# A change to a kernel

A Trainium2 kernel in raw Bass. Each change is traced through the code before it is run; then its result is given, and at the end why.

## The inputs

From the reference program:

~~~python
kernel_name = 'mk_gnn_resnorm_d4_gnn_r8_968a6b'
~~~

The reference program's inputs, by name, type and shape:

~~~text
x: float32 [6250, 64]
src: int32 [200000]
dst: int32 [200000]
edge_attr_16: float32 [200000, 16]
edge_type_16: int32 [200000]
edge_weight: float32 [200000]
L0_gnn_W: float32 [16, 64, 64]
L2_gnn_W1: float32 [64, 64]
L2_gnn_b1: float32 [64]
L2_gnn_W2: float32 [64, 64]
L2_gnn_b2: float32 [64]
L3_gnn_ew1: float32 [145, 128]
L3_gnn_eb1: float32 [128]
L3_gnn_ew2: float32 [128, 128]
L3_gnn_eb2: float32 [128]
L3_gnn_nw1: float32 [192, 128]
L3_gnn_nb1: float32 [128]
L3_gnn_nw2: float32 [128, 64]
L3_gnn_nb2: float32 [64]
~~~

## The kernel

This version passes the check below. Parts that the changes do not touch are left out, as marked.

~~~python
from contextlib import ExitStack
import concourse.bass as bass
from concourse import mybir
N, E, F, H, A, RELS = 6250, 200000, 64, 128, 16, 16
P = 128
NT = -(-N // P)
NP = NT * P
CH = 56
NCH = -(-E // (P * CH))
KT = NCH * CH
EP = KT * P
GR = 4
# ... lines 13 to 32 left out
TILE_GROUPS = [list(range(t, min(t + GR, NT))) for t in range(0, NT, GR)]
def gnn_kernel(nc, x, src, dst, etype, src_t, dst_t, attr_t, attr_rows, rel_w, gcn_w, bias_rows, ew1, we, ew2, hid_b,
               eb2_rows, nw1x, nw1a, nw2, out):
    f32, bf16, i32 = mybir.dt.float32, mybir.dt.bfloat16, mybir.dt.int32
    ALU, ACT, AX = mybir.AluOpType, mybir.ActivationFunctionType, mybir.AxisListType
    ds = bass.ds
    ctx = ExitStack()
    with ctx, nc.allow_non_contiguous_dma(reason="columns of the edge lists"):
        def sb(name, shape, dt=f32):
            return ctx.enter_context(nc.sbuf_tensor(name, shape, dt))
        def sem(name):
            return ctx.enter_context(nc.semaphore(name))
        def rows(col):
            return bass.IndirectOffsetOnAxis(ap=col, axis=0)
        rel_table = nc.dram_tensor("rel_table", [NP * RELS, F], f32).ap()
# ... lines 48 to 61 left out
        keys = nc.dram_tensor("keys", [EP + 4 * P, 2], f32).ap()
# ... lines 63 to 68 left out
        cross = sb("cross", [P, NP])
        xt = sb("xt", [P, NP])
        X = sb("X", [P, NT, F])
        node = sb("node", [P, 3 * NT * F])
        S1, S2, S3 = (node[:, i * NT * F:(i + 1) * NT * F].rearrange("p (t f) -> p t f", f=F) for i in range(3))
        gbuf = [sb(f"gbuf{u}", [P, CH * F]) for u in range(2)]
        rbuf = [sb(f"rbuf{u}", [P, CH * F]) for u in range(2)]
        G, R = ([b[:, :].rearrange("p (k f) -> p k f", f=F) for b in bufs] for bufs in (gbuf, rbuf))
        GE, QE = ([b[:, :].rearrange("p (k h) -> p k h", h=H) for b in bufs] for bufs in (gbuf, rbuf))
        get_rows = sb("get_rows", [P, 2, CH], i32)
        put_rows = sb("put_rows", [P, 2, CE], i32)
        ident = sb("ident", [P, P])
        before = sb("before", [P, P], bf16)
# ... lines 82 to 95 left out
        deg, has, inv, dinv, tmp, tot, mean, var = (sb(n, [P, NT]) for n in ("deg", "has", "inv", "dinv", "tmp", "tot", "mean", "var"))
# ... lines 97 to 109 left out
        win_hl = node[:, NP:NP + KT].bitcast(bf16).rearrange("p (a k) -> p a k", a=2)
        place_off = node[:, NP + KT:NP + 2 * KT]
# ... lines 112 to 115 left out
        key_slot = sb("key_slot", [P, 4, WT, 2 * WJ])
        key_rel = sb("key_rel", [P, WT, WJ])
        irregular = sb("irregular", [P, 1], i32)
        shuffled = sb("shuffled", [P, 1], i32)
# ... lines 120 to 126 stand in the diff
        begun = sem("begun")
        def wait_counts(eng, *waits):
            counts = [n if isinstance(n, int) else eng.to_reg(n) for _, n in waits]
            eng.wait_ge(begun, 1)
# ... lines 131 to 138 left out
        class Chain:
            def __init__(self):
                self.sem, self.n = sem("dve_chain"), 0
            def link(self, ins):
                self.n += 1
# ... lines 144 to 152 stand in the diff
            falls = rbuf[1][:, 0:KT]
            block = nc.Block()
            with block:
                @block.sync
                def _(sp):
                    sp.dma_start(dst_i, dst).then_inc(loaded, 16)
                    sp.dma_start(src_i[:, :], src).then_inc(loaded, 16)
                    sp.dma_start(typ_i, etype).then_inc(loaded, 16)
                    sp.dma_start(X[:, :, :], x.rearrange("(t p) f -> p t f", p=P)).then_inc(loaded, 16)
                    sp.wait_ge(preset, 1)
                    sp.dma_start(near_dst[1:P, 0:1], dst[0:P - 1, KT - 1:KT]).then_inc(near, 16)
                    sp.wait_ge(loaded, 16 * 4)
                @block.scalar
                def _(act):
                    for a, b in ((cross[0:F, 0:RELS * F], rel_w), (gcn_s[:, :, :], gcn_w), (bias_s[:, :, :], bias_rows),
                                 (eb2_s[:, :], eb2_rows), (ew1_s[:, :], ew1), (we_s[:, :], we), (ew2_s[:, :], ew2),
                                 (hid_s[:, :], hid_b), (nw1x_s[:, :], nw1x), (nw1a_s[:, :], nw1a), (nw2_s[:, :], nw2)):
                        act.dma_start(a, b).then_inc(weights, 16)
                    act.wait_ge(weights, 16 * 11)
# ... lines 172 to 195 left out
                def _(dve):
                    dve.wait_ge(made, 2)
                    nc.vector.tensor_copy(count_bf[:, :], count_i[:, :])
                    nc.vector.tensor_copy(dump[:, :], dump_i[:, :])
                    dve.wait_ge(weights, 16 * 11)
                    nc.vector.tensor_scalar(we_s[0:1, :], we_s[0:1, :], 1.0 / CUTOFF, None, ALU.mult)
                    dve.wait_ge(loaded, 16 * 4)
                    nc.vector.tensor_tensor(falls[:, 1:KT], dst_i[:, 1:KT], dst_i[:, 0:KT - 1], ALU.is_lt)
                    dve.wait_ge(near, 16)
                    ch.link(nc.vector.tensor_tensor(falls[:, 0:1], dst_i[:, 0:1], near_dst[:, 0:1], ALU.is_lt))
                    nc.vector.tensor_reduce(tmp[:, 0:1], falls, AX.X, ALU.max).then_inc(flagged, 1)
                    dve.wait_ge(summed, 1)
                    nc.vector.tensor_scalar(shuffled[:, :], PS[0][:, 0:1], 1.0, None, ALU.min)
                @block.tensor
                def _(pe):
                    pe.wait_ge(made, 2)
                    pe.wait_ge(flagged, 1)
                    nc.tensor.matmul(PS[0][:, 0:1], ones[:, :], tmp[:, 0:1], start=True, stop=True).then_inc(summed, 1)
        def order_edges():
            srt_in, init, row_in, row_used, idx, cur_in, made, put, totals, table_in, pre, start_out = (
                sem(f"o_{n}") for n in ("srt", "init", "row", "row_used", "idx", "cur", "made", "put", "totals",
                                        "table_in", "pre", "start_out"))
            rec_in, relaid, chain, idx2, cur2, made2 = (
                sem(f"o_{n}") for n in ("rec_in", "relaid", "chain", "idx2", "cur2", "made2"))
            moved = [sem(f"o_moved{a}") for a in range(4)]
# ... lines 221 to 234 left out
            with block:
# ... lines 236 to 271 left out
                def _(pool):
                    flag = pool.value_load(shuffled[0:1, 0:1], min_val=0, max_val=1)
                    with pool.If(flag != 0):
                        pool.wait_ge(init, 16)
                        def count_step(k, first):
                            nc.gpsimd.tensor_copy(at, dst_i[:, ds(k, 1)]).then_inc(idx, 1)
                            waits = [(idx, k + 1)]
                            if not first:
                                waits.append((put, k * 16))
# ... lines 281 to 283 left out
                            nc.gpsimd.indirect_dma_start(cursor, rows(target), count, None).then_inc(put, 16)
                        steps(pool, count_step)
                        pool.wait_ge(start_out, 16)
                        def move_step(k, first):
# ... lines 288 to 296 left out
                            for a, (to, of) in enumerate(((by_dst["dst"], v_dst), (by_dst["src"], v_src),
                                                          (by_dst["type"], v_typ), (by_dst_rows, rec))):
                                nc.gpsimd.indirect_dma_start(to, rows(place), of, None).then_inc(moved[a], 16)
                        steps(pool, move_step)
                        for a in range(4):
                            pool.wait_ge(moved[a], 16 * KT)
# ... lines 303 to 305 left out
                def _(dve):
                    flag = dve.value_load(shuffled[0:1, 0:1], min_val=0, max_val=1)
                    with dve.If(flag != 0):
                        def count_step(k, first):
                            done = [0]
                            def link(ins):
                                done[0] += 1
                                ins.then_inc(chain, 1)
                                dve.wait_ge(chain, k * LINKS + done[0])
# ... lines 315 to 331 left out
                        nc.vector.tensor_copy(tot[:, :], PS[1][:, 0:NT]).then_inc(row_used, 1)
                        dve.wait_ge(row_used, KT + 1)
                        nc.vector.tensor_tensor_scan(tmp[:, :], ones[:, 0:NT], tot[:, :], 0.0, ALU.mult, ALU.add).then_inc(row_used, 1)
                        dve.wait_ge(row_used, KT + 2)
                        nc.vector.tensor_tensor(tmp[:, :], tmp[:, :], tot[:, :], ALU.subtract).then_inc(row_used, 1)
                        dve.wait_ge(row_used, KT + 3)
                        nc.vector.tensor_tensor(tmp[:, :], tmp[:, :], PS[0][:, 0:NT], ALU.add).then_inc(pre, 1)
                        dve.wait_ge(pre, 1)
                        nc.vector.tensor_tensor(tmp[:, :], tmp[:, :], deg[:, :], ALU.subtract).then_inc(pre, 1)
                        def place_step(k, first):
# ... lines 342 to 345 left out
                            nc.vector.tensor_tensor(place, begin, rank[:, ds(k, 1)], ALU.add).then_inc(made2, 1)
                        steps(dve, place_step)
                    with dve.Else():
                        nc.vector.memset(tot[:, :], 0.0)
                @block.tensor
                def _(pe):
                    flag = pe.value_load(shuffled[0:1, 0:1], min_val=0, max_val=1)
                    with pe.If(flag != 0):
                        pe.wait_ge(table_in, 16)
                        nc.tensor.matmul(PS[0][:, 0:NT], upto[:, :], deg[:, :], start=True, stop=True)
# ... lines 356 to 367 stand in the diff
                @block.sync
                def _(sp):
                    sp.wait_ge(preset, 1)
                    sp.dma_start(near_dst[1:P, 0:1], dst_i[0:P - 1, KT - 1:KT]).then_inc(near, 16)
                    sp.dma_start(near_dst[0:P - 1, 1:2], dst_i[1:P, 0:1]).then_inc(near, 16)
                    sp.wait_ge(split, 2)
# ... lines 374 to 380 stand in the diff
                    for a, mask in enumerate((~127, 127)):
                        ch.link(nc.vector.tensor_scalar(part_i, srt_i, mask, None, ALU.bitwise_and))
                        ch.link(nc.vector.tensor_copy(srt_bf[:, a, :], part_i))
                    nc.vector.tensor_scalar(row_idx[:, :], src_i[:, :], float(RELS), None, ALU.mult).then_inc(split, 2)
                    dve.wait_ge(split, 2)
                    nc.vector.tensor_tensor(same[:, 1:KT], dst_i[:, 1:KT], dst_i[:, 0:KT - 1], ALU.is_equal)
# ... lines 387 to 389 left out
                    ch.link(nc.vector.tensor_copy(dst_tile[:, :], part_i))
                    ch.link(nc.vector.tensor_scalar(part_i, dst_i, P - 1, None, ALU.bitwise_and))
                    ch.link(nc.vector.tensor_scalar(place_off, part_i, -1.0, 0.5, ALU.mult, ALU.add))
# ... lines 393 to 399 stand in the diff
                    ch.link(nc.vector.tensor_scalar(part_i, src_i[:, :], P - 1, None, ALU.bitwise_and))
                    nc.vector.tensor_copy(pair[:, :, 1], part_i).then_inc(split, 1)
                    dve.wait_ge(split, 3)
                    nc.vector.tensor_copy(last_dst[:, :], dst_i[:, KT - 1:KT])
                    nc.vector.tensor_copy(first_dst[:, :], dst_i[:, 0:1])
# ... lines 405 to 463 stand in the diff
                return
            value = eng.value_load(flag[0:1, 0:1], min_val=0, max_val=1)
            with eng.If(value != 0):
# ... lines 467 to 469 left out
        idx_ready, gathered, scanned, stored = (
            [sem(f"{n}{u}") for u in range(2)] for n in ("idx_ready", "gathered", "scanned", "stored"))
        def gather_pass(l, table, index, flag=None):
            past = l * (NCH // 2)
            block = nc.Block()
            with block:
                @block.gpsimd
                def _(pool):
                    def chunk(i, u, c, first):
# ... lines 479 to 481 left out
                        nc.gpsimd.tensor_copy(get_rows[:, u, :], index[:, ds(c * CH, CH)]).then_inc(idx_ready[u], 1)
# ... lines 483 to 511 left out
                def _(sp):
                    def chunk(i, u, c, first):
# ... lines 514 to 516 left out
                        sp.dma_start(sums[l][:, ds(c * CH, CH), :], R[u]).then_inc(stored[u], 16)
# ... lines 518 to 715 left out
        def act_counts(act, i, u, c):
            for h in range(2):
# ... lines 718 to 720 left out
                for w in range(WT):
                    if batch_at(h, w) is not None:
                        act_degrees(act, c, u, batch_at(h, w), False)
                    act.wait_ge(win_used, t * WT + (w + 5))
                    nc.scalar.copy(
                        tile_counts[h].rearrange("p (s d) -> p d s", d=P)[:, w * WN:(w + 1) * WN, :],
                        PS[w % 4][:, 0:WC].rearrange("p (d s) -> p d s", s=NT)).then_inc(win_taken, 1)
                wait_counts(act, (win_taken, t * WT + (WT + 4)))
                act.dma_start(counts[ds(t, 1), :, :].rearrange("o p n -> (o p) n"), tile_counts[h]).then_inc(counts_out[h], 16)
        def collect(l, flag=None):
            banks = [list(range(t, min(t + 8, NT))) for t in range(0, NT, 8)]
            block = nc.Block()
            with block:
                @block.gpsimd
                def _(pool):
                    by_edge = sums[l].rearrange("p k f -> (p k) f")
                    def body():
                        for t in range(NT):
                            nc.gpsimd.indirect_dma_start(S1[:, t, :], None, by_edge, rows(end_row[:, t:t + 1])).then_inc(fetched, 16)
                    only_if(pool, flag, body)
                @block.tensor
                def _(pe):
                    def body():
                        for b, tiles in enumerate(banks):
                            for j, t in enumerate(tiles):
                                ins = nc.tensor.matmul(PS[b][:, j * F:(j + 1) * F], cross[:, t * P:(t + 1) * P],
                                                       R[1][:, CH - 1, :], start=True, stop=True)
                        ins.then_inc(carried, 1)
                    only_if(pe, flag, body)
                @block.vector
                def _(dve):
                    def body():
                        dve.wait_ge(fetched, 16 * NT * (l + 1))
                        nc.vector.tensor_tensor(S1, S1, over_f(has), ALU.mult).then_inc(masked, 1)
                        dve.wait_ge(masked, l + 1)
# ... lines 756 to 766 stand in the diff
            parts = xt[:, 0:NT * PARTS * F // 2].bitcast(bf16).rearrange("p (t a f) -> p t a f", a=PARTS, f=F)
            rest = node[:, 2 * NT * F:3 * NT * F].rearrange("p (t f) -> p t f", f=F)
            bufs = [b[:, 0:NP // 2].bitcast(bf16) for b in gbuf + rbuf]
            def in_fours(eng, body):
# ... lines 771 to 783 left out
            with block:
                @block.sync
                def _(sp):
                    def tile(i, s, t, first):
                        if not first:
                            wait_counts(sp, (product_ps, t + (before_t - 3)))
                        sp.dma_start(bufs[s], counts[ds(t, 1), :, :].rearrange("o p n -> (o p) n")).then_inc(tile_in[s], 16)
                    unless(sp, lambda: in_fours(sp, tile))
                @block.tensor
                def _(pe):
                    def tile(i, s, t, first):
                        past = turn * (NT // 4 + (s == 0))
                        pe.wait_ge(tile_in[s], i * 16 + 16 * (past + 1))
                        if not first:
                            pe.wait_ge(product_sb, t + (before_t - 3))
# ... lines 799 to 803 left out
                    def body():
                        pe.wait_ge(parted, 5 * (turn + 1))
# ... lines 806 to 808 left out
                def _(dve):
                    def tile(i, s, t, first):
                        dve.wait_ge(product_ps, t + (before_t + 1))
# ... lines 812 to 817 stand in the diff
                        for n, (to, of, less) in enumerate(steps):
                            if less is None:
                                ins = nc.vector.tensor_copy(to, of)
                            else:
# ... lines 822 to 827 stand in the diff
            cum_sb, doubled, deg_sb, prefix, root, rooted, over, overs = (
                sem(n) for n in ("cum_sb", "doubled", "deg_sb", "prefix", "root", "rooted", "over", "overs"))
            steps = gbuf[0][:, 0:P]
            block = nc.Block()
            with block:
                @block.tensor
                def _(pe):
                    pe.wait_ge(cum_sb, 2)
                    nc.tensor.matmul(PS[3][:, 0:NT], steps, tot[:, :], start=True, stop=True).then_inc(doubled, 1)
                    pe.wait_ge(deg_sb, 1)
                    nc.tensor.matmul(PS[0][:, 0:NT], upto[:, :], deg[:, :], start=True, stop=True)
                    nc.tensor.matmul(PS[1][:, 0:NT], ones[:, :], deg[:, :], start=True, stop=True).then_inc(prefix, 1)
                    pe.wait_ge(over, 1)
                    nc.tensor.matmul(PS[2][:, 0:1], ones[:, :], mean[:, 0:1], start=True, stop=True).then_inc(overs, 1)
                @block.scalar
                def _(act):
                    act.wait_ge(root, 1)
                    nc.scalar.activation(tmp[:, :], tmp[:, :], ACT.Sqrt).then_inc(rooted, 1)
                @block.vector
                def _(dve):
                    nc.vector.tensor_tensor(steps[:, 1:P], ident[:, 1:P], ident[:, 0:P - 1], ALU.subtract)
                    nc.vector.tensor_tensor(steps[:, 0:1], ident[:, 0:1], ident[:, P - 1:P], ALU.add).then_inc(cum_sb, 1)
                    nc.vector.tensor_scalar(tot[:, :], PS[7][:, 0:NT], 0.5, None, ALU.mult).then_inc(cum_sb, 1)
                    dve.wait_ge(doubled, 1)
                    nc.vector.tensor_copy(deg[:, :], PS[3][:, 0:NT]).then_inc(deg_sb, 1)
# ... lines 853 to 856 left out
                    nc.vector.tensor_scalar(tmp[:, :], deg[:, :], 1.0, None, ALU.add).then_inc(root, 1)
# ... lines 858 to 872 left out
                    ch.link(nc.vector.tensor_tensor(tot[:, :], dump[:, 1:1 + NT], tmp[:, :], ALU.subtract))
                    ch.link(nc.vector.tensor_scalar(mean[:, :], has[:, :], -1.0, 1.0, ALU.mult, ALU.add))
                    ch.link(nc.vector.tensor_tensor(tot[:, :], tot[:, :], mean[:, :], ALU.mult))
                    nc.vector.tensor_tensor(start_row[:, :], tmp[:, :], tot[:, :], ALU.add)
                    dve.wait_ge(counted, 1)
                    nc.vector.tensor_scalar(cross[:, :], cross[:, :], last_dst[:, 0:1], goes_out[:, 0:1],
                                            ALU.is_equal, ALU.mult)
        def centre(Y, scratch, first=0, last=NT):
            n = [P, last - first, F]
            over = mean[:, first:last].rearrange("p (t o) -> p t o", o=1).to_broadcast(n)
            ch.link(nc.vector.tensor_reduce(mean[:, first:last], Y, AX.X, ALU.add))
            ch.link(nc.vector.tensor_scalar(mean[:, first:last], mean[:, first:last], 1.0 / F, None, ALU.mult))
# ... lines 885 to 898 stand in the diff
            norm = min(l, 2) + 1
            banks = [list(range(t, min(t + 8, NT))) for t in range(0, NT, 8)]
            block = nc.Block()
            def bank3(b, n):
                return PS[b][:, 0:n * F].rearrange("p (t f) -> p t f", f=F)
            with block:
# ... lines 905 to 916 stand in the diff
                            for j, t in enumerate(tiles):
                                ins = nc.tensor.matmul(PS[b][:, j * F:(j + 1) * F], xt[0:F, t * P:(t + 1) * P],
                                                       gcn_s[:, l - 2, :], start=True, stop=True)
                        ins.then_inc(mixed, 1)
                    else:
                        pe.wait_ge(begun, 1)
# ... lines 923 to 929 stand in the diff
                @block.vector
# ... lines 931 to 945 stand in the diff
                            ins = nc.vector.tensor_tensor(S3[:, tiles[0]:tiles[-1] + 1, :], bank3(b, len(tiles)), bias, ALU.add)
                        ch.link(ins)
# ... lines 948 to 954 stand in the diff
                    nc.vector.tensor_copy(tot[:, 0:1], mean[:, 0:1]).then_inc(ready, 1)
                if l < 3:
                    @block.sync
                    def _(sp):
                        def body():
                            sp.wait_ge(ready, l + 1)
                            sp.dma_start(node_table[l].rearrange("(t p) f -> p t f", p=P), X[:, :, :] if l == 0 else S2)\
                                .then_inc(tabled, 16)
                            sp.wait_ge(tabled, 16 * (l + 1))
                        only_if(sp, irregular, body)
        OWN_HALVES = [list(range(0, CH // 8)), list(range(CH // 8, len(TILE_GROUPS)))]
# ... lines 966 to 969 left out
        def edge_tables():
            tr_ps, tr_sb, mm, got_p, got_q, stored, put, first, own_ps, own_sb, own_stored = (
                sem(f"et_{n}") for n in ("tr_ps", "tr_sb", "mm", "p", "q", "stored", "put", "first", "own_ps", "own_sb",
# ... lines 973 to 976 left out
            with block:
                @block.tensor
                def _(pe):
                    pe_transpose(pe, X, PS[0:2], tr_ps, tr_sb)
                    for g, tiles in enumerate(TILE_GROUPS):
                        pe.wait_ge(tr_sb, g + 1)
# ... lines 983 to 989 left out
                        ins.then_inc(mm, 1)
# ... lines 991 to 999 left out
                def _(act):
                    act_untranspose(act, PS[0:2], tr_ps, tr_sb)
                    for g, tiles in enumerate(TILE_GROUPS):
                        act.wait_ge(mm, g + 1)
                        nc.scalar.copy(Qn[:, tiles[0]:tiles[-1] + 1, :], bank(1, g, tiles)).then_inc(got_q, 1)
                    for g, tiles in enumerate(TILE_GROUPS):
                        act.wait_ge(own_ps, g + 1)
                        nc.scalar.copy(own(g), PS[6 + g % 2][:, 0:len(tiles) * P]).then_inc(own_sb, 1)
                @block.vector
                def _(dve):
                    for g, tiles in enumerate(TILE_GROUPS):
                        dve.wait_ge(mm, g + 1)
                        nc.vector.tensor_copy(Pn[:, tiles[0]:tiles[-1] + 1, :], bank(0, g, tiles)).then_inc(got_p, 1)
                    dve.wait_ge(tr_ps, len(TILE_GROUPS))
                    nc.vector.scalar_tensor_tensor(out=X[:, :, :], in0=X[:, :, :], scalar=2.0,
                                                   in1=bias_s[:, 2:3, :].to_broadcast([P, NT, F]), op0=ALU.mult, op1=ALU.add)
                    nc.vector.tensor_copy(same[:, 0:1], comes_in[:, :])
                @block.sync
                def _(sp):
                    sp.wait_ge(got_p, len(TILE_GROUPS))
                    sp.wait_ge(got_q, len(TILE_GROUPS))
                    sp.dma_start(p_table.rearrange("(t p) h -> p t h", p=P), Pn).then_inc(stored, 16)
                    sp.dma_start(q_table.rearrange("(t p) h -> p t h", p=P), Qn).then_inc(stored, 16)
                    sp.wait_ge(own_sb, len(TILE_GROUPS))
                    for half in OWN_HALVES:
                        low, high = half[0] * GR * P, min((half[-1] + 1) * GR * P, NP)
                        sp.dma_start(x_hidden[:, low:high], gbuf[half[0] > 0][:, 0:high - low]).then_inc(own_stored, 16)
                    sp.wait_ge(stored, 32)
                    sp.wait_ge(own_stored, 32)
                @block.gpsimd
                def _(pool):
                    pool.wait_ge(got_q, len(TILE_GROUPS))
                    for t in range(NT):
                        nc.gpsimd.indirect_dma_start(q_starts, rows(start_row[:, t:t + 1]), Qn[:, t, :], None).then_inc(put, 16)
                    pool.wait_ge(stored, 32)
                    nc.gpsimd.indirect_dma_start(q_in[:, :], None, q_table, rows(first_dst[:, 0:1])).then_inc(first, 16)
                    pool.wait_ge(put, 16 * NT)
                    pool.wait_ge(first, 16)
        def edge_mlp():
# ... lines 1039 to 1043 left out
            put = [sem(f"e_put{j}") for j in range(GR)]
# ... lines 1045 to 1070 left out
            with block:
                @block.sync
                def _(sp):
                    def chunk(i, u, c, first):
                        if not first:
                            wait_counts(sp, (added, (c - 1) * NG), (q_done, c))
                        sp.dma_start(QE[u], q_rows[:, ds(c * CE, CE), :]).then_inc(q_landed[u], 16)
                        if not first:
                            wait_counts(sp, (z1_ps, (c - 1) * NG), (eq_ps, (c - 1) * NG))
                        sp.dma_start(attr_s[u], edge_attr[:, ds(c * (CE * P), CE * P)]).then_inc(attr_in[u], 16)
                        sp.dma_start(src_rows[u], src_split[:, ds(c * (CE * P), CE * P)]).then_inc(rows_in[u], 16)
                    sp.wait_ge(attr_there, 16)
                    by_pairs(sp, NCE, chunk)
                @block.gpsimd
                def _(pool):
# ... lines 1086 to 1104 left out
                    def turn(i, u, c, first):
# ... lines 1106 to 1117 left out
                def _(dve):
# ... lines 1119 to 1124 left out
                    def add(c, u, g, b, least):
                        part = GE[u][:, g * GR:(g + 1) * GR, :]
# ... lines 1127 to 1244 left out
        def finish():
# ... lines 1246 to 1254 left out
            def part(j, k):
# ... lines 1256 to 1263 left out
            with block:
                @block.sync
                def _(sp):
                    for k in range(NPC):
                        low, high = cols(k)
                        for j in range(GR):
                            sp.dma_start(part(j, k).rearrange("p (t h) -> p t h", h=H),
                                         agg_table[j][low:high, :].rearrange("(t p) h -> p t h", p=P)).then_inc(table_in[k], 16)
                    sp.wait_ge(normed, 1)
                    whole = N // P
                    sp.dma_start(out[0:whole * P, :].rearrange("(t p) f -> p t f", p=P), X[:, 0:whole, :]).then_inc(written, 16)
                    sp.dma_start(out[whole * P:N, :], X[0:N - whole * P, whole, :]).then_inc(written, 16)
                    sp.wait_ge(written, 32)
# ... lines 1277 to 1306 left out
                def _(act):
                    for half in OWN_HALVES:
                        low, high = half[0] * GR * P, min((half[-1] + 1) * GR * P, NP)
                        act.dma_start(gbuf[half[0] > 0][:, 0:high - low], x_hidden[:, low:high]).then_inc(own_in, 16)
                    for s in range(NGR + 2):
                        if s < NGR:
# ... lines 1313 to 1316 left out
                            nc.scalar.copy(aT[s % 2][:, 0:n], PS[s % 2][:, 0:n]).then_inc(a_sb, 1)
# ... lines 1318 to 1324 left out
                    act.wait_ge(var_made, 4)
                    nc.scalar.activation(var[:, :], var[:, :], ACT.Sqrt).then_inc(root_made, 1)
                @block.vector
                def _(dve):
                    dve.wait_ge(own_in, 32)
                    for s in range(NGR + 4):
                        for k in range(NPC):
                            if s == pieces[k][0]:
                                dve.wait_ge(table_in[k], 16 * GR)
                                for j in range(1, GR):
                                    nc.vector.tensor_tensor(part(0, k), part(0, k), part(j, k), ALU.add).then_inc(summed, 1)
# ... lines 1336 to 1343 left out
                        if 0 <= s - 4 < NGR:
                            g = s - 4
                            tiles = TILE_GROUPS[g]
                            rows3 = X[:, tiles[0]:tiles[-1] + 1, :]
                            dve.wait_ge(u_ps, g + 1)
                            nc.vector.tensor_tensor(rows3, PS[4 + g % 2][:, 0:len(tiles) * F].rearrange("p (t f) -> p t f", f=F),
                                                    rows3, ALU.add).then_inc(u_sb, 1)
                            for piece in pieces:
                                if g == piece[-1]:
# ... lines 1353 to 1364 stand in the diff
        node_stage(0)
        for l in (1, 2, 3):
            gather_pass(l, node_table[l - 1], src_i, irregular)
            collect(l, irregular)
            product(l, X[:, :, :] if l == 1 else S2)
# ... lines 1370 to 1415 left out
~~~

## The check

Each version is built for the chip and then run in the instruction-level simulator with its race detector on. The run must end, and the outputs must be finite and agree with the reference within bounds. A version can fail by a data race, a semaphore race, a deadlock, NaN or inf, wrong values, a read of memory that it has not written, or a refusal by the build. The simulator fills memory that was never written with NaN and refuses most reads of bytes that still belong to an earlier tile. The race detector takes semaphore waits and drains, with what follows from them, as order. Queue order serves between TensorE's matmuls and transposes, except in the row-tile case below; on another engine it does not order a compute instruction's write after an earlier compute instruction's read, whatever the distance. It also counts as data races, when nothing orders them, two engines on one PSUM bank and 32-partition quadrant, reads included; two matmuls from different row tiles of one tiling mode into one bank and quadrant; and two Pool instructions in which different Q7 cores both read or both write the same 16 partitions, the cores being counted from each operand's start partition. A wait on an engine's compute instruction covers its earlier compute instructions. Most reads of SBUF or PSUM bytes last written under another tensor's name are refused, padding included.

## Change 1, to the kernel above

~~~diff
--- before.py
+++ after.py
@@ -120,7 +120,7 @@
         attr_there = sem("attr_there")
         dst_i = rbuf[0][:, 0:KT].bitcast(i32)
         typ_i = rbuf[0][:, KT:2 * KT].bitcast(i32)
-        srt_i = xt[:, 0:KT].bitcast(i32)
+        srt_i = node[:, 2 * KT:3 * KT].bitcast(i32)
         PS = [ctx.enter_context(nc.psum_tensor(f"PS{i}", [P, 512], f32)) for i in range(8)]
         def over_f(col):
             return col[:, :].rearrange("p (t o) -> p t o", o=1).to_broadcast([P, NT, F])
@@ -144,9 +144,9 @@
                 ins.then_inc(self.sem, 1)
                 nc.vector.wait_ge(self.sem, self.n)
         ch = Chain()
-        fetched, carried, ready, tabled, var_made, root_made, nd_tr_ps, nd_tr_sb, mixed, u_made = (
+        fetched, carried, ready, tabled, var_made, root_made, nd_tr_ps, nd_tr_sb, mixed = (
             sem(n) for n in ("fetched", "carried", "ready", "tabled", "var_made", "root_made", "nd_tr_ps", "nd_tr_sb",
-                             "mixed", "u_made"))
+                             "mixed"))
         def check_order():
             loaded, weights, preset, near, made, summed, flagged = (
                 sem(n) for n in ("loaded", "weights", "preset", "near", "made", "viol_sum", "flagged"))
@@ -356,12 +356,56 @@
                         nc.tensor.matmul(PS[1][:, 0:NT], ones[:, :], deg[:, :], start=True, stop=True).then_inc(totals, 1)
                     with pe.Else():
                         nc.tensor.matmul(PS[0][:, 0:1], ones[:, :], ones[:, 0:1], start=True, stop=True)
+        def pe_transpose(pe, rows3, banks, ps_sem, sb_sem):
+            for g, tiles in enumerate(TILE_GROUPS):
+                if g >= 2:
+                    pe.wait_ge(sb_sem, g - 1)
+                for j, t in enumerate(tiles):
+                    ins = nc.tensor.transpose(banks[g % 2][0:F, j * P:(j + 1) * P], rows3[:, t, :], ident[:, :])
+                ins.then_inc(ps_sem, 1)
+        def act_untranspose(act, banks, ps_sem, sb_sem, done=0):
+            for g, tiles in enumerate(TILE_GROUPS):
+                act.wait_ge(ps_sem, done + g + 1)
+                n = len(tiles) * P
+                nc.scalar.copy(xt[0:F, g * GR * P:g * GR * P + n], banks[g % 2][0:F, 0:n]).then_inc(sb_sem, 1)
+        rel_tr_ps, rel_tr_sb, rel_mm, rel_sb = (sem(f"rel_{n}") for n in ("tr_ps", "tr_sb", "mm", "sb"))
+        rel_put = [sem(f"rel_put{u}") for u in range(2)]
+        def pe_relations(pe):
+            pe_transpose(pe, X, PS[0:2], rel_tr_ps, rel_tr_sb)
+            for t in range(NT):
+                pe.wait_ge(rel_tr_sb, t // GR + 1)
+                if t >= 2:
+                    pe.wait_ge(rel_sb, 2 * (t - 1))
+                for h in range(2):
+                    ins = nc.tensor.matmul(PS[2 + 2 * (t % 2) + h][:, :], xt[0:F, t * P:(t + 1) * P],
+                                           cross[0:F, h * 512:(h + 1) * 512], start=True, stop=True)
+                ins.then_inc(rel_mm, 1)
+        def act_relations(act):
+            act_untranspose(act, PS[0:2], rel_tr_ps, rel_tr_sb)
+            for t in range(NT):
+                u = t % 2
+                act.wait_ge(rel_mm, t + 1)
+                if t >= 2:
+                    act.wait_ge(rel_put[u], 16 * (t // 2))
+                for h in range(2):
+                    nc.scalar.copy(gbuf[u][:, h * 512:(h + 1) * 512], PS[2 + 2 * u + h][:, :]).then_inc(rel_sb, 1)
+                act.wait_ge(rel_sb, 2 * (t + 1))
+                act.dma_start(rel_table[t * P * RELS:(t + 1) * P * RELS, :].rearrange("(p r) f -> p (r f)", r=RELS),
+                              gbuf[u][:, 0:RELS * F]).then_inc(rel_put[u], 16)
+            for u in range(2):
+                act.wait_ge(rel_put[u], 16 * ((NT + 1 - u) // 2))
         def edge_lists():
             preset, near, wide_done, split, first_in = (sem(f"l_{n}") for n in ("preset", "near", "wide", "split", "first"))
             part_i = rbuf[1][:, 0:KT].bitcast(i32)
-            srt_bf = xt[:, KT:2 * KT].bitcast(bf16).rearrange("p (a k) -> p a k", a=2)
+            srt_bf = node[:, 3 * KT:4 * KT].bitcast(bf16).rearrange("p (a k) -> p a k", a=2)
             block = nc.Block()
             with block:
+                @block.tensor
+                def _(pe):
+                    pe_relations(pe)
+                @block.scalar
+                def _(act):
+                    act_relations(act)
                 @block.gpsimd
                 def _(pool):
                     nc.gpsimd.memset(near_dst[:, :], -1).then_inc(preset, 1)
@@ -374,7 +418,7 @@
                     sp.dma_start(src_split.rearrange("a (p k) -> p a k", p=P), srt_bf).then_inc(wide_done, 16)
                     sp.dma_start(keys[EP:EP + 4 * P, :].rearrange("(p a) b -> p (a b)", p=P), minus[:, :]).then_inc(wide_done, 16)
                     sp.wait_ge(split, 3)
-                    sp.dma_start(keys[0:EP, :].rearrange("(p k) b -> p (k b)", p=P), gbuf[0][:, 0:2 * KT]).then_inc(wide_done, 16)
+                    sp.dma_start(keys[0:EP, :].rearrange("(p k) b -> p (k b)", p=P), node[:, 0:2 * KT]).then_inc(wide_done, 16)
                     sp.wait_ge(wide_done, 48)
                 @block.vector
                 def _(dve):
@@ -393,7 +437,7 @@
                     for a, (shift, mask) in enumerate(((8, 31), (3, 31))):
                         ch.link(nc.vector.tensor_scalar(part_i, dst_i, shift, mask, ALU.logical_shift_right, ALU.bitwise_and))
                         ch.link(nc.vector.tensor_copy(win_hl[:, a, :], part_i))
-                    pair = gbuf[0][:, 0:2 * KT].rearrange("p (k b) -> p k b", b=2)
+                    pair = node[:, 0:2 * KT].rearrange("p (k b) -> p k b", b=2)
                     ch.link(nc.vector.tensor_scalar(part_i, src_i[:, :], 7, None, ALU.logical_shift_right))
                     ch.link(nc.vector.scalar_tensor_tensor(out=pair[:, :, 0], in0=dst_i, scalar=float(NT), in1=part_i,
                                                            op0=ALU.mult, op1=ALU.add))
@@ -405,59 +449,6 @@
                     dve.wait_ge(near, 32)
                     nc.vector.tensor_tensor(comes_in[:, :], near_dst[:, 0:1], dst_i[:, 0:1], ALU.is_equal)
                     nc.vector.tensor_tensor(goes_out[:, :], near_dst[:, 1:2], dst_i[:, KT - 1:KT], ALU.is_equal)
-        def pe_transpose(pe, rows3, banks, ps_sem, sb_sem):
-            for g, tiles in enumerate(TILE_GROUPS):
-                if g >= 2:
-                    pe.wait_ge(sb_sem, g - 1)
-                for j, t in enumerate(tiles):
-                    ins = nc.tensor.transpose(banks[g % 2][0:F, j * P:(j + 1) * P], rows3[:, t, :], ident[:, :])
-                ins.then_inc(ps_sem, 1)
-        def act_untranspose(act, banks, ps_sem, sb_sem, done=0):
-            for g, tiles in enumerate(TILE_GROUPS):
-                act.wait_ge(ps_sem, done + g + 1)
-                n = len(tiles) * P
-                nc.scalar.copy(xt[0:F, g * GR * P:g * GR * P + n], banks[g % 2][0:F, 0:n]).then_inc(sb_sem, 1)
-        def relation_table():
-            tr_ps, tr_sb, mm, half_v, half_s = (sem(n) for n in ("rel_tr_ps", "rel_tr_sb", "rel_mm", "rel_v", "rel_s"))
-            put = [sem(f"rel_put{u}") for u in range(2)]
-            block = nc.Block()
-            with block:
-                @block.tensor
-                def _(pe):
-                    pe_transpose(pe, X, PS[0:2], tr_ps, tr_sb)
-                    for t in range(NT):
-                        pe.wait_ge(tr_sb, t // GR + 1)
-                        if t >= 2:
-                            pe.wait_ge(half_v, t - 1)
-                            pe.wait_ge(half_s, t - 1)
-                        for h in range(2):
-                            ins = nc.tensor.matmul(PS[2 + 2 * (t % 2) + h][:, :], xt[0:F, t * P:(t + 1) * P],
-                                                   cross[0:F, h * 512:(h + 1) * 512], start=True, stop=True)
-                        ins.then_inc(mm, 1)
-                @block.scalar
-                def _(act):
-                    act_untranspose(act, PS[0:2], tr_ps, tr_sb)
-                    for t in range(NT):
-                        act.wait_ge(mm, t + 1)
-                        if t >= 2:
-                            act.wait_ge(put[t % 2], 16 * (t // 2))
-                        nc.scalar.copy(gbuf[t % 2][:, 512:1024], PS[3 + 2 * (t % 2)][:, :]).then_inc(half_s, 1)
-                @block.vector
-                def _(dve):
-                    for t in range(NT):
-                        dve.wait_ge(mm, t + 1)
-                        if t >= 2:
-                            dve.wait_ge(put[t % 2], 16 * (t // 2))
-                        nc.vector.tensor_copy(gbuf[t % 2][:, 0:512], PS[2 + 2 * (t % 2)][:, :]).then_inc(half_v, 1)
-                @block.sync
-                def _(sp):
-                    for t in range(NT):
-                        sp.wait_ge(half_v, t + 1)
-                        sp.wait_ge(half_s, t + 1)
-                        sp.dma_start(rel_table[t * P * RELS:(t + 1) * P * RELS, :].rearrange("(p r) f -> p (r f)", r=RELS),
-                                     gbuf[t % 2][:, 0:RELS * F]).then_inc(put[t % 2], 16)
-                    for u in range(2):
-                        sp.wait_ge(put[u], 16 * ((NT + 1 - u) // 2))
         def only_if(eng, flag, body):
             if flag is None:
                 body()
@@ -756,11 +747,23 @@
                         dve.wait_ge(carried, l + 1)
                         for b, tiles in enumerate(banks):
                             part = S1[:, tiles[0]:tiles[-1] + 1, :]
-                            nc.vector.tensor_tensor(part, part, PS[b][:, 0:len(tiles) * F].rearrange("p (t f) -> p t f", f=F),
-                                                    ALU.add)
+                            ins = nc.vector.tensor_tensor(
+                                part, part, PS[b][:, 0:len(tiles) * F].rearrange("p (t f) -> p t f", f=F), ALU.add)
+                        if l:
+                            ch.link(ins)
+                            own_part(l)
+                            ch.link(nc.vector.tensor_tensor(S1, S1, over_f(inv if l == 1 else dinv), ALU.mult))
+                            nc.vector.tensor_tensor(S1, S1, S3, ALU.add)
                     only_if(dve, flag, body)
         masked, parted, product_ps, product_sb = (sem(n) for n in ("masked", "parted", "product_ps", "product_sb"))
         tile_in = [sem(f"tile_in{s}") for s in range(4)]
+        def own_part(l):
+            if l == 1:
+                ch.link(nc.vector.tensor_tensor(tot[:, :], deg[:, :], inv[:, :], ALU.mult))
+                ch.link(nc.vector.tensor_scalar(tot[:, :], tot[:, :], 2.0, None, ALU.add))
+                ch.link(nc.vector.tensor_tensor(S3, X[:, :, :], over_f(tot), ALU.mult))
+            else:
+                ch.link(nc.vector.tensor_tensor(S3, S2, over_f(dinv), ALU.mult))
         def product(l, values):
             turn = l - 1
             before_t = turn * NT
@@ -812,6 +815,10 @@
                         nc.vector.tensor_reduce(S1[:, ds(t, 1), :].rearrange("p o f -> p (o f)"),
                                                 PS[s][:, 0:PARTS * F].rearrange("p (a f) -> p f a", f=F),
                                                 AX.X, ALU.add).then_inc(product_sb, 1)
+                        dve.wait_ge(product_sb, t + (before_t + 1))
+                        nc.vector.scalar_tensor_tensor(out=S1[:, ds(t, 1), :], in0=S1[:, ds(t, 1), :],
+                                                       scalar=(inv if l == 1 else dinv)[:, ds(t, 1)], in1=S3[:, ds(t, 1), :],
+                                                       op0=ALU.mult, op1=ALU.add)
                     def body():
                         steps = ((parts[:, :, 0, :], values, None), (rest, values, parts[:, :, 0, :]),
                                  (parts[:, :, 1, :], rest, None), (rest, rest, parts[:, :, 1, :]), (parts[:, :, 2, :], rest, None))
@@ -822,6 +829,7 @@
                                 ins = nc.vector.tensor_tensor(to, of, less, ALU.subtract)
                             ins.then_inc(parted, 1)
                             dve.wait_ge(parted, 5 * turn + n + 1)
+                        own_part(l)
                         in_fours(dve, tile)
                     unless(dve, body)
         def degrees():
@@ -885,14 +893,14 @@
             ch.link(nc.vector.tensor_tensor(Y, Y, over, ALU.subtract))
             ch.link(nc.vector.tensor_tensor(scratch, Y, Y, ALU.mult))
             ch.link(nc.vector.tensor_reduce(var[:, first:last], scratch, AX.X, ALU.add))
-        def scale(dve, Y, n):
+        def scale(dve, Y, n, to):
             nc.vector.tensor_scalar(var[:, :], var[:, :], 1.0 / F, EPS, ALU.mult, ALU.add).then_inc(var_made, 1)
             dve.wait_ge(root_made, n)
             ch.link(nc.vector.reciprocal(var[:, :], var[:, :]))
-            ch.link(nc.vector.tensor_tensor(Y, Y, over_f(var), ALU.mult))
-        def layer_norm(dve, Y, scratch, n):
+            ch.link(nc.vector.tensor_tensor(to, Y, over_f(var), ALU.mult))
+        def layer_norm(dve, Y, scratch, n, to=None):
             centre(Y, scratch)
-            scale(dve, Y, n)
+            scale(dve, Y, n, Y if to is None else to)
         def node_stage(l):
             turn = l - 2
             done = max(turn, 0) * len(TILE_GROUPS)
@@ -905,12 +913,11 @@
                 @block.tensor
                 def _(pe):
                     if l >= 2:
-                        pe.wait_ge(u_made, turn + 1)
                         for g, tiles in enumerate(TILE_GROUPS):
-                            if g >= 1:
-                                pe.wait_ge(nd_tr_sb, done + g)
+                            if g >= 2:
+                                pe.wait_ge(nd_tr_sb, done + g - 1)
                             for j, t in enumerate(tiles):
-                                ins = nc.tensor.transpose(PS[7][0:F, j * P:(j + 1) * P], S1[:, t, :], ident[:, :])
+                                ins = nc.tensor.transpose(PS[6 + g % 2][0:F, j * P:(j + 1) * P], S1[:, t, :], ident[:, :])
                             ins.then_inc(nd_tr_ps, 1)
                         pe.wait_ge(nd_tr_sb, done + len(TILE_GROUPS))
                         for b, tiles in enumerate(banks):
@@ -923,7 +930,7 @@
                 @block.scalar
                 def _(act):
                     if l >= 2:
-                        act_untranspose(act, [PS[7], PS[7]], nd_tr_ps, nd_tr_sb, done)
+                        act_untranspose(act, PS[6:8], nd_tr_ps, nd_tr_sb, done)
                     if l != 2:
                         act.wait_ge(var_made, norm)
                         nc.scalar.activation(var[:, :], var[:, :], ACT.Sqrt).then_inc(root_made, 1)
@@ -931,15 +938,7 @@
                 def _(dve):
                     if l == 0:
                         ch.link(nc.vector.tensor_tensor(X[:, :, :], X[:, :, :], S1, ALU.add))
-                    elif l == 1:
-                        ch.link(nc.vector.tensor_tensor(S2, X[:, :, :], over_f(deg), ALU.mult))
-                        ch.link(nc.vector.tensor_tensor(S1, S1, S2, ALU.add))
-                        ch.link(nc.vector.tensor_tensor(S1, S1, over_f(inv), ALU.mult))
-                        ch.link(nc.vector.tensor_tensor(S1, S1, X[:, :, :], ALU.add))
-                        ch.link(nc.vector.tensor_tensor(X[:, :, :], S1, X[:, :, :], ALU.add))
-                    else:
-                        ch.link(nc.vector.tensor_tensor(S1, S1, S2, ALU.add))
-                        nc.vector.tensor_tensor(S1, S1, over_f(dinv), ALU.mult).then_inc(u_made, 1)
+                    elif l >= 2:
                         dve.wait_ge(mixed, turn + 1)
                         for b, tiles in enumerate(banks):
                             bias = bias_s[:, l - 2:l - 1, :].to_broadcast([P, len(tiles), F])
@@ -948,7 +947,9 @@
                         ch.link(nc.vector.tensor_scalar(S3, S3, 0.0, None, ALU.max))
                         if l == 3:
                             ch.link(nc.vector.tensor_tensor(X[:, :, :], X[:, :, :], S3, ALU.add))
-                    if l != 2:
+                    if l == 1:
+                        layer_norm(dve, S1, S3, norm, X[:, :, :])
+                    elif l != 2:
                         layer_norm(dve, X[:, :, :], S1, norm)
                     if l in (1, 2):
                         ch.link(nc.vector.tensor_tensor(S2, X[:, :, :] if l == 1 else S3, over_f(dinv), ALU.mult))
@@ -1353,12 +1354,11 @@
                                     dve.wait_ge(u_sb, g + 1)
                                     first, last = piece[0] * GR, tiles[-1] + 1
                                     centre(X[:, first:last, :], S1[:, first:last, :], first, last)
-                    scale(dve, X[:, :, :], 4)
+                    scale(dve, X[:, :, :], 4, X[:, :, :])
                     nc.vector.tensor_copy(tot[:, 0:1], mean[:, 0:1]).then_inc(normed, 1)
         check_order()
         order_edges()
         edge_lists()
-        relation_table()
         gather_pass(0, rel_table, row_idx)
         degrees()
         collect(0)
~~~

### Trace

1. Hunks in order.
   - `srt_i`: xt[0:KT] to node[2KT:3KT].
   - `u_made` dropped.
   - `pe_relations`/`act_relations` now run inside the `edge_lists` block, using X, xt, cross, gbuf0/1, PS0..5, `rel_*`. The old `relation_table` is removed, and DVE and SP no longer take part in it.
   - `srt_bf` and `pair`: to node[3KT:4KT] and node[0:2KT].
   - `collect`: for l>0 it gains `ch.link` calls, `own_part(l)` and a scaling of S1, inside the body given to `only_if`.
   - `product`: `own_part(l)` before the tiles and a `scalar_tensor_tensor` per tile, inside `unless`.
   - `scale`/`layer_norm`: a destination argument.
   - `node_stage`: PS6/PS7 for the transposes; the l==1 and l>=2 sums are removed.
   - `finish` passes X to `scale`; the `relation_table()` call is removed.

2. Layout of node. NT=49, F=64, NP=6272, NCH=28, KT=1568; node is 9408 wide. `pair` takes 0..3136, `srt_i` 3136..4704, `srt_bf` 4704..6272, `win_hl` 6272..7840, `place_off` 7840..9408. The five are disjoint and end exactly at 9408. All are views of one tensor name. Whether `order_edges` keeps anything else in node while `srt_i` is filled lies in lines left out; nothing printed there conflicts.

3. Does the relation work collide with the list work in the same block? The printed DVE and SP lines there use rbuf0/1, node and small tensors. PE and ACT use X, xt, cross, gbuf and PS0..5. No DVE line printed there touches PSUM, gbuf, xt or X. X, cross and ident come from the earlier block, whose loads are waited for with `loaded` and `weights`. No overlap appears.

4. Relation pipeline, by hand.
   - Transposes: 13 groups; g=2 waits for `rel_tr_sb` 1, so PS0 has been copied out. Tile t=0 waits for `rel_tr_sb` 1, t=48 for 13.
   - t=2: PE waits for `rel_sb` >= 2, both copies of t=0, before refilling PS2/PS3. t=48 waits for 94, tiles 0..46.
   - ACT at t=2 waits for `rel_put[0]` >= 16 before rewriting gbuf0, and its DMA waits for `rel_sb` >= 6, the completion of its own copies. At t=48 it waits for 384 on slot 0, the 24 earlier stores.
   - Tail: slot 0 waits for 16*25=400, slot 1 for 16*24=384, matching 25 even and 24 odd tiles. `gather_pass(0)` therefore follows the finished table.
   This pipeline closes on both read and write sides, with no circular wait.

5. `node_stage` transposes. Group g=2 waits for `nd_tr_sb` done+1, the copy out of PS6 by group 0. The seven output banks are PS0..PS6, and PE waits for done+13 before them, so reuse of PS6 is ordered. S1 was written in an earlier block, so losing `u_made` leaves no printed race. The destination argument in `scale` for l==1 reads S1 and writes X, after `centre(S1, S3)`.

6. Arithmetic. Layer 1 formerly gave (S1 + X*deg)*inv + 2X; now S1*inv + X*(deg*inv+2), the same. Layers 2 and 3 formerly gave (S1+S2)*dinv; now S1*dinv + S2*dinv. In `product`, `rest` is the same bytes as S3, but `own_part` comes after the fifth split step and its wait `5 * turn + n + 1`, so the overwrite is late enough. The per-tile fused op waits for `product_sb` t+before_t+1 after the reduce, so it does not read S1 stale.

7. Now the counter behind `ch.link`: `self.n += 1`, then `ins.then_inc(self.sem, 1)` and `nc.vector.wait_ge(self.sem, self.n)`. The number `n` moves while the kernel is being traced; the semaphore moves only if the instruction executes. Are links placed under a run-time branch? Yes: `only_if(dve, flag, body)` reaches `with eng.If(value != 0):` when flag is `irregular`, and `product` hands its body to `unless`. The two are opposite outcomes of one flag, as the driver calls `collect(l, irregular)` then `product(l, ...)`.

8. Count for l=1, with n0 the value before `collect(1)`. In `collect`: one link on `ins`, three in `own_part`, one on the multiplication: 5. In `product`: three in `own_part`. Tracing both raises n to n0+8.
   - Flag 0: `collect` is skipped, so the semaphore stays at n0. In `product` the first link, on `tot = deg*inv`, raises the semaphore to n0+1 and waits for n0+6. Only DVE links raise it, and DVE is the engine waiting.
   - Flag 1: `collect` runs and reaches n0+5. `product` is skipped. In `node_stage(1)`, the first link in `centre(S1, ...)` raises it to n0+6 and waits for n0+9.
   Both branches stop. For l=2 and 3 the counts are 3 against 1, so they would differ as well.

9. Could an unseen line make up the difference? Parts of `only_if` (467..469) and the body of `unless` are left out, so an Else that raises the chain cannot be excluded outright. Nothing printed raises `dve_chain` anywhere but in `link`. The visible older conditional bodies use private counts whose bases are fixed by l: `masked` waits for l+1, `parted` for 5*turn+n+1. The removed sums in `node_stage` were linked outside any branch. The count for `masked` shows no compensation is needed there: layers are either all taken or all skipped, after the unconditional l=0.

10. Weighing. The merged relation block, the new node offsets and the fused arithmetic hold on the printed lines. The chain count fails on every schedule and for either flag value: DVE waits for increments traced in a branch that was not executed. With regular edges the first stop is expected in `product(1)`, at the first link of `own_part`; the run should not end.

Verdict before the run: it deadlocks (chance of passing: 5 in 100).

### Result

The version deadlocked.

~~~text
DeadlockException: Deadlock detected!
simulate(): machine quiescent with 42 timeline(s) still parked — deadlock:
  core 0 I-19750: parked on SemWait { wait: SyncWait { sync_type: semaphore, id: 151, ant_name: Some("product_ps"), wait_mode: sem_ge_reg, wait_value: None, wait_reg: Some("SP_tmp_8843") }, receive_overhead_ns: 0 }
  core 0 I-9120: parked on SemWait { wait: SyncWait { sync_type: semaphore, id: 152, ant_name: Some("product_sb"), wait_mode: sem_ge_reg, wait_value: None, wait_reg: Some("PE_tmp_9117") }, receive_overhead_ns: 29 }
~~~

## Trying a fix

Steps 7 and 8 found this: DVE stops in `product(1)` at `own_part`, before its tiles. The message's SP wait on `product_ps` and PE wait on `product_sb` starve behind it. Each conditional body needs its own count, since each runs for all three layers or none.

~~~diff
--- before.py
+++ after.py
@@ -145,4 +145,12 @@
                 nc.vector.wait_ge(self.sem, self.n)
         ch = Chain()
+        def linker(name):
+            linked, done = sem(name), [0]
+            def link(ins):
+                done[0] += 1
+                ins.then_inc(linked, 1)
+                nc.vector.wait_ge(linked, done[0])
+            return link
+        collect_link, product_link = linker("collect_chain"), linker("product_chain")
         fetched, carried, ready, tabled, var_made, root_made, nd_tr_ps, nd_tr_sb, mixed = (
             sem(n) for n in ("fetched", "carried", "ready", "tabled", "var_made", "root_made", "nd_tr_ps", "nd_tr_sb",
@@ -751,18 +759,18 @@
                                 part, part, PS[b][:, 0:len(tiles) * F].rearrange("p (t f) -> p t f", f=F), ALU.add)
                         if l:
-                            ch.link(ins)
-                            own_part(l)
-                            ch.link(nc.vector.tensor_tensor(S1, S1, over_f(inv if l == 1 else dinv), ALU.mult))
+                            collect_link(ins)
+                            own_part(l, collect_link)
+                            collect_link(nc.vector.tensor_tensor(S1, S1, over_f(inv if l == 1 else dinv), ALU.mult))
                             nc.vector.tensor_tensor(S1, S1, S3, ALU.add)
                     only_if(dve, flag, body)
         masked, parted, product_ps, product_sb = (sem(n) for n in ("masked", "parted", "product_ps", "product_sb"))
         tile_in = [sem(f"tile_in{s}") for s in range(4)]
-        def own_part(l):
+        def own_part(l, link):
             if l == 1:
-                ch.link(nc.vector.tensor_tensor(tot[:, :], deg[:, :], inv[:, :], ALU.mult))
-                ch.link(nc.vector.tensor_scalar(tot[:, :], tot[:, :], 2.0, None, ALU.add))
-                ch.link(nc.vector.tensor_tensor(S3, X[:, :, :], over_f(tot), ALU.mult))
+                link(nc.vector.tensor_tensor(tot[:, :], deg[:, :], inv[:, :], ALU.mult))
+                link(nc.vector.tensor_scalar(tot[:, :], tot[:, :], 2.0, None, ALU.add))
+                link(nc.vector.tensor_tensor(S3, X[:, :, :], over_f(tot), ALU.mult))
             else:
-                ch.link(nc.vector.tensor_tensor(S3, S2, over_f(dinv), ALU.mult))
+                link(nc.vector.tensor_tensor(S3, S2, over_f(dinv), ALU.mult))
         def product(l, values):
             turn = l - 1
@@ -830,5 +838,5 @@
                             ins.then_inc(parted, 1)
                             dve.wait_ge(parted, 5 * turn + n + 1)
-                        own_part(l)
+                        own_part(l, product_link)
                         in_fours(dve, tile)
                     unless(dve, body)
~~~

With regular edges the `product_chain` count climbs by 3, 1, 1 over the layers; otherwise `collect_chain` climbs by 5, 3, 3. The untaken count is never awaited, and `dve_chain` loses its conditional links. Two semaphores are added, but the change had freed two: `u_made` and one of the relation set. The remaining risk is a race or wrong value after `product(1)`, which the deadlock hid; the printed lines suggest none. Chance of passing: 82 in 100.

The patched version passed the check.

The pass confirms that the deadlock is gone and that no second fault stood behind it in this check; the patched version was not run on a chip. The patch cures the fault and gives up no part of the change. The waits parked in the first run stand in `product`, the body for regular edges; no printed result shows a run through the conditional body of `collect`, so that branch stays untested here. "Each conditional body needs its own count" is too strong: an `Else` that raises `dve_chain` by as many links as were skipped would also end the deadlock.

## Why change 1 failed

A wait for a count taken at tracing ends only if the increments that execute on the path taken reach that count. The rule comes from the code of `link`: `self.n` moves at tracing, the semaphore at execution. Before the change the linked sums stood in `node_stage`, outside any branch, and the printed conditional bodies waited on counts such as `masked` and `parted`, with bases fixed by `l`.

A chip would hang too: the count cannot be reached, and the Trainium skill's page on hangs lists unsatisfiable semaphore waits as a cause.

The trace in hindsight. The forecast before the first run was right, and steps 7 and 8 decided it; their link counts recount correctly for all three layers. The result bears on the doubt in step 9: no left-out line made up the missing counts on the branch that ran. The parked waits fit the skipped-`collect` case of step 8; the stop for the other flag value rests on the count alone. Step 3 took `ident` as ready although the lines that fill it are left out, and step 2 left other uses of `node` in `order_edges` open. The patched version keeps both and passes.

To carry over. When instructions that bump a counter at trace time are moved into bodies chosen by a run-time flag, count the semaphore along each branch and check that the next wait is reachable on both.
